# A change to a kernel

A Trainium2 kernel in raw Bass. Each change is traced through the code before it is run; then its result is given, and at the end why.

## The inputs

The reference program's inputs, by name, type and shape:

~~~text
x: float32 [8, 512, 2048]
itok_B_4_50: int32 [8]
itok_B_0_23: int32 [8]
L0_cond_A: float32 [64, 2048, 16]
L0_cond_B: float32 [64, 16, 2048]
L1_cond_W: float32 [2048, 2048]
L1_cond_b: float32 [2048]
L1_cond_lora_As: float32 [32, 2048, 16]
L1_cond_lora_Bs: float32 [32, 16, 2048]
~~~

## The kernel

This version passes the check below.

~~~python
from contextlib import ExitStack
import concourse.bass as bass
from concourse import mybir
F32 = mybir.dt.float32
F32R = mybir.dt.float32r
I32 = mybir.dt.int32
ALU = mybir.AluOpType
ACT = mybir.ActivationFunctionType
P = 128
NB = 8
T = 512
D = 2048
C = D // P
R = 16
REP = P // R
Q = 4
QC = C // Q
SCALE1 = 32.0 / R
XG = 2
XSLOTS = 4
DMA = 16
X_PAIRS = (0, 2)
Y_PAIRS = (3, 7)
PAIRS = C // 2
def build(nc, x, ids0, ids1, a0, b0, w, bias, a1, b1, out):
    with ExitStack() as ctx:
        def sb(name, shape, dt):
            return ctx.enter_context(nc.sbuf_tensor(name, shape, dt))
        def bank(name):
            return ctx.enter_context(nc.psum_tensor(name, [P, T], F32))
        def sem(name):
            return ctx.enter_context(nc.semaphore(name))
        act_hi = [sb(f"act_hi{i}", [P, C, T], F32R) for i in range(2)]
        act_lo = [sb(f"act_lo{i}", [P, C, T], F32R) for i in range(2)]
        x_stage = sb("x_stage", [P, XSLOTS, XG, T], F32)
        y_sum = sb("y_sum", [P, 2, T], F32)
        w_raw = [sb(f"w_raw{i}", [P, C + 1, P], F32) for i in range(2)]
        w_hi = sb("w_hi", [P, C + 1, P], F32R)
        w_lo = sb("w_lo", [P, C, P], F32R)
        down_raw = sb("down_raw", [P, C, R], F32)
        down = sb("down", [P, C, 4, 2, R], F32R)
        up0_raw = sb("up0_raw", [P, D], F32)
        up0 = sb("up0", [P, 2, P], F32R)
        rank0 = sb("rank0", [P, T], F32R)
        rank1 = [sb(f"rank1_{i}", [P, T], F32R) for i in range(2)]
        out_stage = [sb(f"out_stage{i}", [P, T], F32) for i in range(2)]
        bias_sb = sb("bias_sb", [P, C], F32)
        ids_sb = sb("ids_sb", [1, 2, NB], I32)
        acc = [bank(f"acc{i}") for i in range(2)]
        up_ps = [bank(f"up_ps{i}") for i in range(2)]
        down_ps = bank("down_ps")
        ids_loaded = sem("ids_loaded")
        bias_loaded = sem("bias_loaded")
        w_loaded = [sem(f"w_loaded{i}") for i in range(2)]
        x_loaded = [sem(f"x_loaded{i}") for i in range(XSLOTS)]
        down_loaded = sem("down_loaded")
        up0_loaded = sem("up0_loaded")
        w_hi_ready = sem("w_hi_ready")
        w_ready = sem("w_ready")
        quarter_done = sem("quarter_done")
        out_part = sem("out_part")
        out_ready = sem("out_ready")
        out_stored = [sem(f"out_stored{i}") for i in range(2)]
        x_hi_ready = sem("x_hi_ready")
        x_ready = sem("x_ready")
        down_hi_ready = sem("down_hi_ready")
        down_ready = sem("down_ready")
        down_done = sem("down_done")
        rank_hi_ready = sem("rank_hi_ready")
        rank_ready = sem("rank_ready")
        up0_hi_ready = sem("up0_hi_ready")
        up0_ready = sem("up0_ready")
        up0_done = sem("up0_done")
        y_part = sem("y_part")
        y_sum_ready = sem("y_sum_ready")
        y_hi_ready = sem("y_hi_ready")
        y_ready = sem("y_ready")
        block = ctx.enter_context(nc.Block())
        def f32(ap):
            return ap.bitcast(F32)
        def batches(eng, batch):
            with eng.Fori(0, NB // 2 - 1) as i:
                batch(2 * i, 0, True)
                batch(2 * i + 1, 1, True)
            batch(NB - 2, 0, True)
            batch(NB - 1, 1, False)
        @block.sync
        def _(sp):
            def load_w(n, o, s, k, first=False):
                if not first:
                    sp.wait_ge(w_ready, Q * (2 * k + s - 1))
                sp.dma_start(w_raw[s][:, 0:C, :],
                             w[bass.ds(o, 1)].rearrange("u p c f -> (u p) c f")).then_inc(w_loaded[s], DMA)
                a = sp.value_load(ids_sb[0:1, 1, bass.ds(n, 1)], min_val=0, max_val=b1.shape[0] - 1)
                sp.dma_start(
                    w_raw[s][:, C, :],
                    b1[bass.ds(a, 1), bass.ds(o, 1)].rearrange("u v r f -> (u v) r f")
                    .broadcast_to([REP, R, P])).then_inc(w_loaded[s], DMA)
            def load_x(m, g, first=False):
                if not first:
                    sp.wait_ge(x_ready, C * m + XG * (g - XSLOTS + 1))
                sp.dma_start(x_stage[:, g % XSLOTS], x[bass.ds(m, 1), :, XG * g:XG * (g + 1)]
                             .rearrange("u p c t -> (u p) c t")).then_inc(x_loaded[g % XSLOTS], DMA)
            def load_down(m, layer, first=False):
                table = (b0, a1)[layer]
                a = sp.value_load(ids_sb[0:1, layer, bass.ds(m, 1)], min_val=0, max_val=table.shape[0] - 1)
                if not first:
                    sp.wait_ge(down_ready, 2 * m + layer)
                sp.dma_start(down_raw[:, :, :], table[bass.ds(a, 1)].rearrange("u p c r -> (u p) c r"))\
                  .then_inc(down_loaded, DMA)
            def load_up0(m, first=False):
                a = sp.value_load(ids_sb[0:1, 0, bass.ds(m, 1)], min_val=0, max_val=a0.shape[0] - 1)
                if not first:
                    sp.wait_ge(up0_ready, PAIRS * m)
                sp.dma_start(up0_raw[:, :], a0[bass.ds(a, 1)].broadcast_to([REP, R, D]))\
                  .then_inc(up0_loaded, DMA)
            sp.dma_start(ids_sb[:, 0, :], ids0).then_inc(ids_loaded, DMA)
            sp.dma_start(ids_sb[:, 1, :], ids1).then_inc(ids_loaded, DMA)
            for g in range(XSLOTS):
                load_x(0, g, first=True)
            sp.wait_ge(ids_loaded, 2 * DMA)
            load_down(0, 0, first=True)
            load_up0(0, first=True)
            for g in range(XSLOTS, C // XG):
                load_x(0, g)
            load_w(0, 0, 0, 0, first=True)
            load_w(0, 1, 1, 0, first=True)
            load_down(0, 1)
            sp.dma_start(bias_sb[:, :], bias).then_inc(bias_loaded, DMA)
            for g in range(2):
                load_x(1, g)
            def batch(n, par, ahead):
                m = n + 1
                def pair(j, x_groups=((), ()), fresh=False):
                    for s in range(2):
                        if fresh:
                            if ahead:
                                load_w(m, s, s, PAIRS * m)
                        else:
                            load_w(n, 2 * (j + 1) + s, s, PAIRS * n + j + 1)
                        for g in x_groups[s]:
                            load_x(m, g)
                if ahead:
                    load_down(m, 0)
                    load_up0(m)
                    pair(0, ((2, 3), (4, 5)))
                    pair(1, ((6, 7), ()))
                    pair(2)
                    load_down(m, 1)
                    with sp.Fori(Y_PAIRS[0], Y_PAIRS[1]) as j:
                        pair(j)
                else:
                    with sp.Fori(0, PAIRS - 1) as j:
                        pair(j)
                if not ahead:
                    return
                pair(PAIRS - 1, fresh=True)
                if isinstance(n, int):
                    return
                for g in range(2):
                    load_x(n + 2, g)
            batches(sp, batch)
        @block.tensor
        def _(pe):
            def multiply_quarter(t, q, par):
                s = t[1]
                for c in range(QC * q, QC * (q + 1)):
                    pe.matmul(acc[s][:, :], w_hi[:, c, :], act_hi[par][:, c, :], start=(c == 0), stop=False)
                    pe.matmul(acc[s][:, :], w_hi[:, c, :], act_lo[par][:, c, :], start=False, stop=False)
                    mm = pe.matmul(acc[s][:, :], w_lo[:, c, :], act_hi[par][:, c, :],
                                   start=False, stop=(c == C - 1))
                mm.then_inc(quarter_done, 1)
            def step(n, o, s, par, between=None):
                t = C * n + o
                pe.wait_ge(out_part, t + 1)
                for q in range(Q):
                    pe.wait_ge(w_ready, Q * t + q + 1)
                    if q == Q - 1:
                        pe.wait_ge(rank_ready, 2 * n + 2)
                        pe.matmul(acc[s][:, :], w_hi[:, C, :], rank1[par][:, :], start=False, stop=False)
                    multiply_quarter((t, s), q, par)
                    if q == 1 and between:
                        between()
            def down_project(m, layer, par):
                pe.wait_ge(down_ready, 2 * m + layer + 1)
                for c in range(C):
                    if c % QC == 0:
                        pe.wait_ge((x_ready, y_ready)[layer], C * m + c + QC)
                    weights = down[:, c, :, :, :].rearrange("p g h r -> p (g h r)")
                    pe.matmul(down_ps[:, :], weights, act_hi[par][:, c, :], start=(c == 0), stop=False)
                    mm = pe.matmul(down_ps[:, :], weights, act_lo[par][:, c, :], start=False, stop=(c == C - 1))
                mm.then_inc(down_done, 1)
            def up_project(m, k, first=False):
                pe.wait_ge(rank_ready, 2 * m + 1)
                pe.wait_ge(up0_ready, PAIRS * m + k + 1)
                if not first:
                    pe.wait_ge(y_part, C * m + 2 * k)
                for i in range(2):
                    pe.matmul(up_ps[i][:, :], up0[:, i, :], rank0[:, :], start=True, stop=True)\
                      .then_inc(up0_done, 1)
            down_project(0, 0, 0)
            up_project(0, 0, first=True)
            with pe.Fori(1, PAIRS) as k:
                up_project(0, k)
            down_project(0, 1, 0)
            def batch(n, par, ahead):
                m = n + 1
                def pair(j, ups=False):
                    for s in range(2):
                        up = (lambda: up_project(m, 2 * (j - Y_PAIRS[0]) + s)) if ups else None
                        step(n, 2 * j + s, s, par, up)
                def steps_around(j, layer):
                    step(n, 2 * j, 0, par)
                    down_project(m, layer, 1 - par)
                    step(n, 2 * j + 1, 1, par)
                if ahead:
                    with pe.Fori(*X_PAIRS) as j:
                        pair(j)
                    steps_around(2, 0)
                    with pe.Fori(*Y_PAIRS) as j:
                        pair(j, ups=True)
                    steps_around(7, 1)
                else:
                    with pe.Fori(0, PAIRS) as j:
                        pair(j)
            batches(pe, batch)
        @block.scalar
        def _(act):
            def split_w(q, s, k):
                if q == 0:
                    act.wait_ge(w_loaded[s], 2 * DMA * (k + 1))
                end = QC * (q + 1) + (q == Q - 1)
                act.activation(w_hi[:, QC * q:end, :], w_raw[s][:, QC * q:end, :], ACT.Copy)\
                   .then_inc(w_hi_ready, 1)
            def step(n, j, s, auxiliary=(), last=False):
                o = 2 * j + s
                t = C * n + o
                for q in range(Q):
                    if not last:
                        act.wait_ge(quarter_done, Q * t + q + 1)
                        split_w(q, 1 - s, PAIRS * n + j + s)
                    if q < len(auxiliary) and auxiliary[q]:
                        auxiliary[q]()
                act.wait_ge(out_ready, t + 1)
                act.dma_start(out[bass.ds(n, 1), bass.ds(o, 1)].rearrange("u v p t -> (u v p) t"),
                              out_stage[s][:, :]).then_inc(out_stored[s], DMA)
            def split_down(m, layer, first=False):
                d = 2 * m + layer
                act.wait_ge(down_loaded, DMA * (d + 1))
                if not first:
                    act.wait_ge(down_done, d)
                for g in range(4):
                    ins = act.activation(down[:, :, g, 0, :], down_raw[:, :, :], ACT.Copy)
                ins.then_inc(down_hi_ready, 1)
            def split_x(m, c, slot, i, k, par):
                act.wait_ge(x_loaded[slot], DMA * (k + 1))
                act.activation(act_hi[par][:, bass.ds(c, 1), :].rearrange("p u t -> p (u t)"),
                               x_stage[:, slot, i, :], ACT.Copy).then_inc(x_hi_ready, 1)
            def split_rank(m, layer, par):
                dst = (rank0, rank1[par])[layer]
                act.wait_ge(down_done, 2 * m + layer + 1)
                act.activation(dst[:, :], down_ps[:, :], ACT.Copy, scale=(1.0, SCALE1)[layer])\
                   .then_inc(rank_hi_ready, 1)
            def split_up0(m, k, first=False):
                act.wait_ge(up0_loaded, DMA * (m + 1))
                if not first:
                    act.wait_ge(up0_done, C * m + 2 * k)
                act.activation(up0[:, :, :].rearrange("p c f -> p (c f)"),
                               up0_raw[:, bass.ds(2 * P * k, 2 * P)], ACT.Copy).then_inc(up0_hi_ready, 1)
            def split_y(m, k, par):
                for i in range(2):
                    act.wait_ge(y_sum_ready, C * m + 2 * k + i + 1)
                    act.activation(act_hi[par][:, bass.ds(2 * k + i, 1), :].rearrange("p u t -> p (u t)"),
                                   y_sum[:, i, :], ACT.Copy).then_inc(y_hi_ready, 1)
            for s in range(2):
                act.sem_inc(out_stored[s], DMA)
            split_down(0, 0, first=True)
            for c in range(C):
                split_x(0, c, c // XG % XSLOTS, c % XG, c // XG // XSLOTS, 0)
            split_rank(0, 0, 0)
            split_down(0, 1)
            split_up0(0, 0, first=True)
            split_y(0, 0, 0)
            with act.Fori(1, PAIRS) as k:
                split_up0(0, k)
                split_y(0, k, 0)
            for q in range(Q):
                split_w(q, 0, 0)
            split_rank(0, 1, 0)
            def batch(n, par, ahead):
                m, new = n + 1, 1 - par
                loads = C // XG // XSLOTS
                def pair(j, aux=None, last=False):
                    work = aux or (lambda s: ())
                    step(n, j, 0, work(0))
                    step(n, j, 1, work(1), last)
                def x_work(j):
                    def of_step(s):
                        return [(lambda i=i: split_x(m, 8 * j + 4 * s + i,
                                                     2 * s + i // XG, i % XG, loads * m + j, new))
                                for i in range(4)]
                    return of_step
                def y_work(j):
                    def of_step(s):
                        k = 2 * (j - Y_PAIRS[0]) + s
                        return [lambda: split_up0(m, k), None, lambda: split_y(m, k, new)]
                    return of_step
                if not ahead:
                    with act.Fori(0, PAIRS - 1) as j:
                        pair(j)
                    pair(PAIRS - 1, last=True)
                    return
                split_down(m, 0)
                with act.Fori(*X_PAIRS) as j:
                    pair(j, x_work(j))
                step(n, 2, 0)
                split_rank(m, 0, new)
                step(n, 2, 1, (lambda: split_down(m, 1),))
                with act.Fori(*Y_PAIRS) as j:
                    pair(j, y_work(j))
                step(n, 7, 0)
                split_rank(m, 1, new)
                step(n, 7, 1)
            batches(act, batch)
            for s in range(2):
                act.wait_ge(out_stored[s], DMA * (NB * PAIRS + 1))
        @block.vector
        def _(dve):
            def split_w(t, q, s):
                dve.wait_ge(w_hi_ready, Q * t + q + 1)
                if q == Q - 1:
                    for g in (1, 3):
                        rows = slice(32 * g, 32 * (g + 1))
                        dve.tensor_tensor(w_hi[rows, C, :], w_raw[s][rows, C, :], f32(w_hi[rows, C, :]),
                                          ALU.subtract)
                cs = slice(QC * q, QC * (q + 1))
                dve.tensor_tensor(w_lo[:, cs, :], w_raw[s][:, cs, :], f32(w_hi[:, cs, :]), ALU.subtract)\
                   .then_inc(w_ready, 1)
            def half(tile, par, c):
                return tile[par][:, bass.ds(c, 1), :].rearrange("p u t -> p (u t)")
            def finish(n, j, s, par):
                o = 2 * j + s
                t = C * n + o
                dve.wait_ge(quarter_done, Q * (t + 1))
                dve.wait_ge(out_stored[s], DMA * (PAIRS * n + j + 1))
                dve.scalar_tensor_tensor(out=out_stage[s][:, :], in0=acc[s][:, :],
                                         scalar=bias_sb[:, bass.ds(o, 1)], in1=f32(half(act_hi, par, o)),
                                         op0=ALU.add, op1=ALU.add).then_inc(out_part, 1)
                dve.wait_ge(out_part, t + 3)
                dve.tensor_tensor(out_stage[s][:, :], out_stage[s][:, :], f32(half(act_lo, par, o)), ALU.add)\
                   .then_inc(out_ready, 1)
            def step(n, j, s, par, auxiliary=(), last=False):
                t = C * n + 2 * j + s
                for q in range(Q):
                    if not last:
                        split_w(t + 1, q, 1 - s)
                    if q < len(auxiliary) and auxiliary[q]:
                        auxiliary[q]()
                finish(n, j, s, par)
            def split_down(m, layer):
                dve.wait_ge(down_hi_ready, 2 * m + layer + 1)
                for g in range(4):
                    ins = dve.tensor_tensor(down[:, :, g, 1, :], down_raw[:, :, :], f32(down[:, :, g, 0, :]),
                                            ALU.subtract)
                ins.then_inc(down_ready, 1)
            def split_x(m, c, slot, i, par):
                dve.wait_ge(x_hi_ready, C * m + c + 1)
                dve.tensor_tensor(half(act_lo, par, c), x_stage[:, slot, i, :], f32(half(act_hi, par, c)), ALU.subtract)\
                   .then_inc(x_ready, 1)
            def split_rank(m, layer, par):
                dst = (rank0, rank1[par])[layer][P // 2:P, :]
                dve.wait_ge(rank_hi_ready, 2 * m + layer + 1)
                dve.scalar_tensor_tensor(out=dst, in0=down_ps[P // 2:P, :], scalar=(1.0, SCALE1)[layer],
                                         in1=f32(dst), op0=ALU.mult, op1=ALU.subtract)\
                   .then_inc(rank_ready, 1)
            def split_up0(m, k):
                dve.wait_ge(up0_hi_ready, PAIRS * m + k + 1)
                for g in (1, 3):
                    rows = slice(32 * g, 32 * (g + 1))
                    win = up0[rows, :, :].rearrange("p c f -> p (c f)")
                    ins = dve.tensor_tensor(win, up0_raw[rows, bass.ds(2 * P * k, 2 * P)], f32(win),
                                            ALU.subtract)
                ins.then_inc(up0_ready, 1)
            def sum_y(m, k, par):
                for i in range(2):
                    dve.wait_ge(up0_done, C * m + 2 * k + i + 1)
                    dve.tensor_tensor(y_sum[:, i, :], up_ps[i][:, :], f32(half(act_hi, par, 2 * k + i)),
                                      ALU.add).then_inc(y_part, 1)
                for i in range(2):
                    dve.wait_ge(y_part, C * m + 2 * k + i + 1)
                    dve.tensor_tensor(y_sum[:, i, :], y_sum[:, i, :], f32(half(act_lo, par, 2 * k + i)),
                                      ALU.add).then_inc(y_sum_ready, 1)
            def split_y(m, k, par):
                for i in range(2):
                    c = 2 * k + i
                    dve.wait_ge(y_hi_ready, C * m + c + 1)
                    dve.tensor_tensor(half(act_lo, par, c), y_sum[:, i, :], f32(half(act_hi, par, c)),
                                      ALU.subtract).then_inc(y_ready, 1)
            dve.sem_inc(out_part, 2)
            split_down(0, 0)
            for c in range(C):
                split_x(0, c, c // XG % XSLOTS, c % XG, 0)
            split_rank(0, 0, 0)
            split_down(0, 1)
            with dve.Fori(0, PAIRS) as k:
                split_up0(0, k)
                sum_y(0, k, 0)
                split_y(0, k, 0)
            for q in range(Q):
                split_w(0, q, 0)
            split_rank(0, 1, 0)
            dve.wait_ge(bias_loaded, DMA)
            def batch(n, par, ahead):
                m, new = n + 1, 1 - par
                def pair(j, aux=None, last=False):
                    work = aux or (lambda s: ())
                    step(n, j, 0, par, work(0))
                    step(n, j, 1, par, work(1), last)
                def x_work(j):
                    return lambda s: [(lambda i=i: split_x(m, 8 * j + 4 * s + i, 2 * s + i // XG, i % XG, new))
                                      for i in range(4)]
                def y_work(j):
                    def of_step(s):
                        k = 2 * (j - Y_PAIRS[0]) + s
                        return [lambda: split_up0(m, k), None, lambda: sum_y(m, k, new),
                                lambda: split_y(m, k, new)]
                    return of_step
                if not ahead:
                    with dve.Fori(0, PAIRS - 1) as j:
                        pair(j)
                    pair(PAIRS - 1, last=True)
                    return
                split_down(m, 0)
                with dve.Fori(*X_PAIRS) as j:
                    pair(j, x_work(j))
                step(n, 2, 0, par)
                split_rank(m, 0, new)
                step(n, 2, 1, par, (lambda: split_down(m, 1),))
                with dve.Fori(*Y_PAIRS) as j:
                    pair(j, y_work(j))
                step(n, 7, 0, par)
                split_rank(m, 1, new)
                step(n, 7, 1, par)
            batches(dve, batch)
def kernel(x, itok_B_4_50, itok_B_0_23, L0_cond_A, L0_cond_B, L1_cond_W, L1_cond_b,
           L1_cond_lora_As, L1_cond_lora_Bs):
    import numpy as np
    import concourse.bacc as bacc
    from concourse.bass_utils import run_bass_kernel_spmd
    def laid(a, shape, order):
        return np.ascontiguousarray(np.asarray(a).reshape(shape).transpose(order))
    n0, n1 = L0_cond_A.shape[0], L1_cond_lora_As.shape[0]
    arrays = {
        "x": laid(x, (NB, T, C, P), (0, 3, 2, 1)),
        "ids0": laid(itok_B_4_50, (1, NB), (0, 1)),
        "ids1": laid(itok_B_0_23, (1, NB), (0, 1)),
        "a0": laid(L0_cond_A, (n0, D, R), (0, 2, 1)),
        "b0": laid(L0_cond_B, (n0, R, C, P), (0, 3, 2, 1)),
        "w": laid(L1_cond_W, (C, P, C, P), (0, 3, 2, 1)),
        "bias": laid(L1_cond_b, (C, P), (1, 0)),
        "a1": laid(L1_cond_lora_As, (n1, C, P, R), (0, 2, 1, 3)),
        "b1": laid(L1_cond_lora_Bs, (n1, R, C, P), (0, 2, 1, 3)),
    }
    nc = bacc.Bacc("TRN2", target_bir_lowering=False, num_devices=1, dynamic_dma_scratch_size=1024)
    aps = [nc.dram_tensor(name, a.shape, mybir.dt.from_np(a.dtype), kind="ExternalInput").ap()
           for name, a in arrays.items()]
    out = nc.dram_tensor("out", (NB, C, P, T), F32, kind="ExternalOutput").ap()
    build(nc, *aps, out)
    got = run_bass_kernel_spmd(nc, [arrays], core_ids=[0]).results[0]["out"]
    return np.ascontiguousarray(got.transpose(0, 3, 1, 2)).reshape(NB, T, D)
~~~

## The check

Each version is built for the chip and then run in the instruction-level simulator with its race detector on. The run must end, and the outputs must be finite and agree with the reference within bounds. A version can fail by a data race, a semaphore race, a deadlock, NaN or inf, wrong values, a read of memory that it has not written, or a refusal by the build. The simulator fills memory that was never written with NaN and refuses most reads of bytes that still belong to an earlier tile.

## Change 1, to the kernel above

~~~diff
--- before.py
+++ after.py
@@ -19,10 +19,10 @@
 XG = 2
 XSLOTS = 4
 DMA = 16
-X_PAIRS = (0, 2)
-Y_PAIRS = (3, 7)
+X_PAIRS = 2
+Y_PAIR = 3
 PAIRS = C // 2
-def build(nc, x, ids0, ids1, a0, b0, w, bias, a1, b1, out):
+def build(nc, x, ids0, ids1, a0, b0, w, bias, a1, b1, eye, out):
     with ExitStack() as ctx:
         def sb(name, shape, dt):
             return ctx.enter_context(nc.sbuf_tensor(name, shape, dt))
@@ -40,7 +40,9 @@
         down_raw = sb("down_raw", [P, C, R], F32)
         down = sb("down", [P, C, 4, 2, R], F32R)
         up0_raw = sb("up0_raw", [P, D], F32)
-        up0 = sb("up0", [P, 2, P], F32R)
+        up0 = sb("up0", [P, 2, 2, P], F32R)
+        identity_raw = sb("identity_raw", [P, P], F32)
+        identity = sb("identity", [P, P], F32R)
         rank0 = sb("rank0", [P, T], F32R)
         rank1 = [sb(f"rank1_{i}", [P, T], F32R) for i in range(2)]
         out_stage = [sb(f"out_stage{i}", [P, T], F32) for i in range(2)]
@@ -51,6 +53,7 @@
         down_ps = bank("down_ps")
         ids_loaded = sem("ids_loaded")
         bias_loaded = sem("bias_loaded")
+        identity_loaded = sem("identity_loaded")
         w_loaded = [sem(f"w_loaded{i}") for i in range(2)]
         x_loaded = [sem(f"x_loaded{i}") for i in range(XSLOTS)]
         down_loaded = sem("down_loaded")
@@ -101,6 +104,11 @@
                     sp.wait_ge(x_ready, C * m + XG * (g - XSLOTS + 1))
                 sp.dma_start(x_stage[:, g % XSLOTS], x[bass.ds(m, 1), :, XG * g:XG * (g + 1)]
                              .rearrange("u p c t -> (u p) c t")).then_inc(x_loaded[g % XSLOTS], DMA)
+            def store(n, j, s):
+                o = 2 * j + s
+                sp.wait_ge(out_ready, C * n + o + 1)
+                sp.dma_start(out[bass.ds(n, 1), bass.ds(o, 1)].rearrange("u v p t -> (u v p) t"),
+                             out_stage[s][:, :]).then_inc(out_stored[s], DMA)
             def load_down(m, layer, first=False):
                 table = (b0, a1)[layer]
                 a = sp.value_load(ids_sb[0:1, layer, bass.ds(m, 1)], min_val=0, max_val=table.shape[0] - 1)
@@ -118,6 +126,7 @@
             sp.dma_start(ids_sb[:, 1, :], ids1).then_inc(ids_loaded, DMA)
             for g in range(XSLOTS):
                 load_x(0, g, first=True)
+            sp.dma_start(identity_raw[:, :], eye).then_inc(identity_loaded, DMA)
             sp.wait_ge(ids_loaded, 2 * DMA)
             load_down(0, 0, first=True)
             load_up0(0, first=True)
@@ -133,13 +142,13 @@
                 m = n + 1
                 def pair(j, x_groups=((), ()), fresh=False):
                     for s in range(2):
-                        if fresh:
-                            if ahead:
-                                load_w(m, s, s, PAIRS * m)
-                        else:
+                        if not fresh:
                             load_w(n, 2 * (j + 1) + s, s, PAIRS * n + j + 1)
+                        elif ahead:
+                            load_w(m, s, s, PAIRS * m)
                         for g in x_groups[s]:
                             load_x(m, g)
+                        store(n, j, s)
                 if ahead:
                     load_down(m, 0)
                     load_up0(m)
@@ -147,19 +156,21 @@
                     pair(1, ((6, 7), ()))
                     pair(2)
                     load_down(m, 1)
-                    with sp.Fori(Y_PAIRS[0], Y_PAIRS[1]) as j:
+                    with sp.Fori(Y_PAIR, PAIRS - 1) as j:
                         pair(j)
                 else:
                     with sp.Fori(0, PAIRS - 1) as j:
                         pair(j)
-                if not ahead:
-                    return
                 pair(PAIRS - 1, fresh=True)
                 if isinstance(n, int):
                     return
                 for g in range(2):
                     load_x(n + 2, g)
+            for s in range(2):
+                sp.sem_inc(out_stored[s], DMA)
             batches(sp, batch)
+            for s in range(2):
+                sp.wait_ge(out_stored[s], DMA * (NB * PAIRS + 1))
         @block.tensor
         def _(pe):
             def multiply_quarter(t, q, par):
@@ -190,35 +201,50 @@
                     pe.matmul(down_ps[:, :], weights, act_hi[par][:, c, :], start=(c == 0), stop=False)
                     mm = pe.matmul(down_ps[:, :], weights, act_lo[par][:, c, :], start=False, stop=(c == C - 1))
                 mm.then_inc(down_done, 1)
-            def up_project(m, k, first=False):
+            def up_project(m, i, s):
+                k = 2 * i + s
                 pe.wait_ge(rank_ready, 2 * m + 1)
                 pe.wait_ge(up0_ready, PAIRS * m + k + 1)
-                if not first:
-                    pe.wait_ge(y_part, C * m + 2 * k)
-                for i in range(2):
-                    pe.matmul(up_ps[i][:, :], up0[:, i, :], rank0[:, :], start=True, stop=True)\
+                pe.wait_ge(y_part, C * m + 2 * k)
+                for u in range(2):
+                    pe.matmul(up_ps[u][:, :], up0[:, s, u, :], rank0[:, :], start=True, stop=True)\
                       .then_inc(up0_done, 1)
+            def first_up_project(i, s, first=False):
+                k = 2 * i + s
+                pe.wait_ge(rank_ready, 1)
+                pe.wait_ge(up0_ready, k + 1)
+                if not first:
+                    pe.wait_ge(y_ready, 2 * (k - 1))
+                for u in range(2):
+                    ps = (up_ps, acc)[s][u]
+                    pe.matmul(ps[:, :], up0[:, s, u, :], rank0[:, :], start=True, stop=False)
+                    for half in (act_lo, act_hi):
+                        mm = pe.matmul(ps[:, :], identity[:, :], half[0][:, bass.ds(2 * k + u, 1), :]
+                                       .rearrange("p u t -> p (u t)"), start=False, stop=(half is act_hi))
+                    mm.then_inc(up0_done, 1)
             down_project(0, 0, 0)
-            up_project(0, 0, first=True)
-            with pe.Fori(1, PAIRS) as k:
-                up_project(0, k)
+            for s in range(2):
+                first_up_project(0, s, first=True)
+            with pe.Fori(1, PAIRS // 2) as i:
+                for s in range(2):
+                    first_up_project(i, s)
             down_project(0, 1, 0)
             def batch(n, par, ahead):
                 m = n + 1
-                def pair(j, ups=False):
+                def pair(j, window=None):
                     for s in range(2):
-                        up = (lambda: up_project(m, 2 * (j - Y_PAIRS[0]) + s)) if ups else None
+                        up = None if window is None else lambda: up_project(m, window, s)
                         step(n, 2 * j + s, s, par, up)
                 def steps_around(j, layer):
                     step(n, 2 * j, 0, par)
                     down_project(m, layer, 1 - par)
                     step(n, 2 * j + 1, 1, par)
                 if ahead:
-                    with pe.Fori(*X_PAIRS) as j:
+                    with pe.Fori(0, X_PAIRS) as j:
                         pair(j)
                     steps_around(2, 0)
-                    with pe.Fori(*Y_PAIRS) as j:
-                        pair(j, ups=True)
+                    with pe.Fori(0, PAIRS // 2) as i:
+                        pair(Y_PAIR + i, window=i)
                     steps_around(7, 1)
                 else:
                     with pe.Fori(0, PAIRS) as j:
@@ -236,14 +262,11 @@
                 o = 2 * j + s
                 t = C * n + o
                 for q in range(Q):
+                    if q < len(auxiliary) and auxiliary[q]:
+                        auxiliary[q]()
                     if not last:
                         act.wait_ge(quarter_done, Q * t + q + 1)
                         split_w(q, 1 - s, PAIRS * n + j + s)
-                    if q < len(auxiliary) and auxiliary[q]:
-                        auxiliary[q]()
-                act.wait_ge(out_ready, t + 1)
-                act.dma_start(out[bass.ds(n, 1), bass.ds(o, 1)].rearrange("u v p t -> (u v p) t"),
-                              out_stage[s][:, :]).then_inc(out_stored[s], DMA)
             def split_down(m, layer, first=False):
                 d = 2 * m + layer
                 act.wait_ge(down_loaded, DMA * (d + 1))
@@ -261,29 +284,40 @@
                 act.wait_ge(down_done, 2 * m + layer + 1)
                 act.activation(dst[:, :], down_ps[:, :], ACT.Copy, scale=(1.0, SCALE1)[layer])\
                    .then_inc(rank_hi_ready, 1)
-            def split_up0(m, k, first=False):
+            def split_up0(m, i, s, first=False):
+                k = 2 * i + s
                 act.wait_ge(up0_loaded, DMA * (m + 1))
                 if not first:
-                    act.wait_ge(up0_done, C * m + 2 * k)
-                act.activation(up0[:, :, :].rearrange("p c f -> p (c f)"),
+                    act.wait_ge(up0_done, C * m + 2 * (k - 1))
+                act.activation(up0[:, s, :, :].rearrange("p c f -> p (c f)"),
                                up0_raw[:, bass.ds(2 * P * k, 2 * P)], ACT.Copy).then_inc(up0_hi_ready, 1)
-            def split_y(m, k, par):
-                for i in range(2):
-                    act.wait_ge(y_sum_ready, C * m + 2 * k + i + 1)
-                    act.activation(act_hi[par][:, bass.ds(2 * k + i, 1), :].rearrange("p u t -> p (u t)"),
-                                   y_sum[:, i, :], ACT.Copy).then_inc(y_hi_ready, 1)
-            for s in range(2):
-                act.sem_inc(out_stored[s], DMA)
+            def split_y(m, i, s, par):
+                for u in range(2):
+                    c = 4 * i + 2 * s + u
+                    act.wait_ge(y_sum_ready, C * (m - 1) + c + 1)
+                    act.activation(act_hi[par][:, bass.ds(c, 1), :].rearrange("p u t -> p (u t)"),
+                                   y_sum[:, u, :], ACT.Copy).then_inc(y_hi_ready, 1)
+            def first_split_y(i, s):
+                for u in range(2):
+                    c = 4 * i + 2 * s + u
+                    act.wait_ge(up0_done, c + 1)
+                    act.activation(act_hi[0][:, bass.ds(c, 1), :].rearrange("p u t -> p (u t)"),
+                                   (up_ps, acc)[s][u][:, :], ACT.Copy).then_inc(y_hi_ready, 1)
             split_down(0, 0, first=True)
             for c in range(C):
                 split_x(0, c, c // XG % XSLOTS, c % XG, c // XG // XSLOTS, 0)
             split_rank(0, 0, 0)
             split_down(0, 1)
-            split_up0(0, 0, first=True)
-            split_y(0, 0, 0)
-            with act.Fori(1, PAIRS) as k:
-                split_up0(0, k)
-                split_y(0, k, 0)
+            act.wait_ge(identity_loaded, DMA)
+            act.activation(identity[:, :], identity_raw[:, :], ACT.Copy)
+            for s in range(2):
+                split_up0(0, 0, s, first=True)
+            for s in range(2):
+                first_split_y(0, s)
+            with act.Fori(1, PAIRS // 2) as i:
+                for s in range(2):
+                    split_up0(0, i, s)
+                    first_split_y(i, s)
             for q in range(Q):
                 split_w(q, 0, 0)
             split_rank(0, 1, 0)
@@ -300,10 +334,9 @@
                                                      2 * s + i // XG, i % XG, loads * m + j, new))
                                 for i in range(4)]
                     return of_step
-                def y_work(j):
+                def y_work(i):
                     def of_step(s):
-                        k = 2 * (j - Y_PAIRS[0]) + s
-                        return [lambda: split_up0(m, k), None, lambda: split_y(m, k, new)]
+                        return [lambda: split_up0(m, i, s), None, None, lambda: split_y(m, i, s, new)]
                     return of_step
                 if not ahead:
                     with act.Fori(0, PAIRS - 1) as j:
@@ -311,19 +344,17 @@
                     pair(PAIRS - 1, last=True)
                     return
                 split_down(m, 0)
-                with act.Fori(*X_PAIRS) as j:
+                with act.Fori(0, X_PAIRS) as j:
                     pair(j, x_work(j))
                 step(n, 2, 0)
                 split_rank(m, 0, new)
                 step(n, 2, 1, (lambda: split_down(m, 1),))
-                with act.Fori(*Y_PAIRS) as j:
-                    pair(j, y_work(j))
+                with act.Fori(0, PAIRS // 2) as i:
+                    pair(Y_PAIR + i, y_work(i))
                 step(n, 7, 0)
                 split_rank(m, 1, new)
                 step(n, 7, 1)
             batches(act, batch)
-            for s in range(2):
-                act.wait_ge(out_stored[s], DMA * (NB * PAIRS + 1))
         @block.vector
         def _(dve):
             def split_w(t, q, s):
@@ -352,10 +383,10 @@
             def step(n, j, s, par, auxiliary=(), last=False):
                 t = C * n + 2 * j + s
                 for q in range(Q):
+                    if q < len(auxiliary) and auxiliary[q]:
+                        auxiliary[q]()
                     if not last:
                         split_w(t + 1, q, 1 - s)
-                    if q < len(auxiliary) and auxiliary[q]:
-                        auxiliary[q]()
                 finish(n, j, s, par)
             def split_down(m, layer):
                 dve.wait_ge(down_hi_ready, 2 * m + layer + 1)
@@ -373,39 +404,53 @@
                 dve.scalar_tensor_tensor(out=dst, in0=down_ps[P // 2:P, :], scalar=(1.0, SCALE1)[layer],
                                          in1=f32(dst), op0=ALU.mult, op1=ALU.subtract)\
                    .then_inc(rank_ready, 1)
-            def split_up0(m, k):
+            def split_up0(m, i, s):
+                k = 2 * i + s
                 dve.wait_ge(up0_hi_ready, PAIRS * m + k + 1)
                 for g in (1, 3):
                     rows = slice(32 * g, 32 * (g + 1))
-                    win = up0[rows, :, :].rearrange("p c f -> p (c f)")
+                    win = up0[rows, s, :, :].rearrange("p c f -> p (c f)")
                     ins = dve.tensor_tensor(win, up0_raw[rows, bass.ds(2 * P * k, 2 * P)], f32(win),
                                             ALU.subtract)
                 ins.then_inc(up0_ready, 1)
-            def sum_y(m, k, par):
-                for i in range(2):
-                    dve.wait_ge(up0_done, C * m + 2 * k + i + 1)
-                    dve.tensor_tensor(y_sum[:, i, :], up_ps[i][:, :], f32(half(act_hi, par, 2 * k + i)),
+            def sum_y(m, i, s, par):
+                for u in range(2):
+                    c = 4 * i + 2 * s + u
+                    dve.wait_ge(up0_done, C * m + c + 1)
+                    dve.tensor_tensor(y_sum[:, u, :], up_ps[u][:, :], f32(half(act_hi, par, c)),
                                       ALU.add).then_inc(y_part, 1)
-                for i in range(2):
-                    dve.wait_ge(y_part, C * m + 2 * k + i + 1)
-                    dve.tensor_tensor(y_sum[:, i, :], y_sum[:, i, :], f32(half(act_lo, par, 2 * k + i)),
+                for u in range(2):
+                    c = 4 * i + 2 * s + u
+                    dve.wait_ge(y_part, C * m + c + 1)
+                    dve.tensor_tensor(y_sum[:, u, :], y_sum[:, u, :], f32(half(act_lo, par, c)),
                                       ALU.add).then_inc(y_sum_ready, 1)
-            def split_y(m, k, par):
-                for i in range(2):
-                    c = 2 * k + i
+            def split_y(m, i, s, par):
+                for u in range(2):
+                    c = 4 * i + 2 * s + u
                     dve.wait_ge(y_hi_ready, C * m + c + 1)
-                    dve.tensor_tensor(half(act_lo, par, c), y_sum[:, i, :], f32(half(act_hi, par, c)),
+                    dve.tensor_tensor(half(act_lo, par, c), y_sum[:, u, :], f32(half(act_hi, par, c)),
+                                      ALU.subtract).then_inc(y_ready, 1)
+            def first_split_y(i, s):
+                for u in range(2):
+                    c = 4 * i + 2 * s + u
+                    dve.wait_ge(y_hi_ready, c + 1)
+                    dve.tensor_tensor(half(act_lo, 0, c), (up_ps, acc)[s][u][:, :], f32(half(act_hi, 0, c)),
                                       ALU.subtract).then_inc(y_ready, 1)
             dve.sem_inc(out_part, 2)
+            dve.sem_inc(y_part, C)
             split_down(0, 0)
             for c in range(C):
                 split_x(0, c, c // XG % XSLOTS, c % XG, 0)
             split_rank(0, 0, 0)
             split_down(0, 1)
-            with dve.Fori(0, PAIRS) as k:
-                split_up0(0, k)
-                sum_y(0, k, 0)
-                split_y(0, k, 0)
+            for s in range(2):
+                split_up0(0, 0, s)
+            for s in range(2):
+                first_split_y(0, s)
+            with dve.Fori(1, PAIRS // 2) as i:
+                for s in range(2):
+                    split_up0(0, i, s)
+                    first_split_y(i, s)
             for q in range(Q):
                 split_w(0, q, 0)
             split_rank(0, 1, 0)
@@ -419,11 +464,10 @@
                 def x_work(j):
                     return lambda s: [(lambda i=i: split_x(m, 8 * j + 4 * s + i, 2 * s + i // XG, i % XG, new))
                                       for i in range(4)]
-                def y_work(j):
+                def y_work(i):
                     def of_step(s):
-                        k = 2 * (j - Y_PAIRS[0]) + s
-                        return [lambda: split_up0(m, k), None, lambda: sum_y(m, k, new),
-                                lambda: split_y(m, k, new)]
+                        return [lambda: split_up0(m, i, s), None, lambda: sum_y(m, i, s, new),
+                                lambda: split_y(m, i, s, new)]
                     return of_step
                 if not ahead:
                     with dve.Fori(0, PAIRS - 1) as j:
@@ -431,13 +475,13 @@
                     pair(PAIRS - 1, last=True)
                     return
                 split_down(m, 0)
-                with dve.Fori(*X_PAIRS) as j:
+                with dve.Fori(0, X_PAIRS) as j:
                     pair(j, x_work(j))
                 step(n, 2, 0, par)
                 split_rank(m, 0, new)
                 step(n, 2, 1, par, (lambda: split_down(m, 1),))
-                with dve.Fori(*Y_PAIRS) as j:
-                    pair(j, y_work(j))
+                with dve.Fori(0, PAIRS // 2) as i:
+                    pair(Y_PAIR + i, y_work(i))
                 step(n, 7, 0, par)
                 split_rank(m, 1, new)
                 step(n, 7, 1, par)
@@ -460,6 +504,7 @@
         "bias": laid(L1_cond_b, (C, P), (1, 0)),
         "a1": laid(L1_cond_lora_As, (n1, C, P, R), (0, 2, 1, 3)),
         "b1": laid(L1_cond_lora_Bs, (n1, R, C, P), (0, 2, 1, 3)),
+        "eye": np.eye(P, dtype=np.float32),
     }
     nc = bacc.Bacc("TRN2", target_bir_lowering=False, num_devices=1, dynamic_dma_scratch_size=1024)
     aps = [nc.dram_tensor(name, a.shape, mybir.dt.from_np(a.dtype), kind="ExternalInput").ap()
~~~

### Trace

1. The hunks in order.
   - Constants: `X_PAIRS = 2`, `Y_PAIR = 3`; `build` takes `eye`.
   - SBUF: `up0` becomes [P, 2, 2, P]; `identity_raw` and `identity` are new, as is semaphore `identity_loaded`.
   - SP: `store(n, j, s)` is added and called at the end of each `s` trip of `pair`; the identity DMA, two `sem_inc` and the final waits on `out_stored` move in.
   - PE: `up_project(m, i, s)` and `first_up_project`, which uses `up_ps` and `acc` and adds act_lo and act_hi through `identity`.
   - ACT: auxiliaries run before `split_w`; the output DMA is removed; `split_up0`, `split_y` and `first_split_y` take (i, s).
   - DVE: the same reordering; new `sum_y`, `split_y`, `first_split_y`; `dve.sem_inc(y_part, C)`.
   - Host: `eye` array.

2. Space per partition. act 131072, x_stage 16384, y_sum 4096, w_raw 17408, w_hi 8704, w_lo 8192, down_raw 1024, down 8192, up0_raw 8192, up0 2048, identities 1024, ranks 6144, out_stage 4096, small tiles about 128. The sum is 216704. The 224 KiB partition less `dynamic_dma_scratch_size=1024` leaves 228352, so it fits. PSUM keeps five banks.

3. Who writes `identity` before PE reads it? SP loads `identity_raw`; ACT does `act.wait_ge(identity_loaded, DMA)` and then the Copy, which carries no increment. The next ACT instruction is `split_up0(0, 0, 0)`, which increments `up0_hi_ready`; DVE then raises `up0_ready`, on which PE waits with `k + 1`. The Trainium skill on PSUM and engine queues calls the ScalarE queue strict FIFO, so the later instruction's increment covers the Copy. Ones and zeros survive the F32R rounding.

4. The prologue slots of `up0`. k=0 and k=1 use slots 0 and 1 without a wait. k=2 waits `up0_done` >= 2, raised by both matmul groups of k=0, the last reader of slot 0. k=7 waits 12, reached by the end of k=5. At m=1, k=0 the wait is 14, the end of k=6 in the prologue. Each matches the last user of its slot.

5. Prologue banks. k even uses `up_ps`, k odd uses `acc`. For k=2, PE waits `y_ready` >= 2, so DVE has read both banks of k=0, and ACT before it by `y_hi_ready`. k=7 waits 12, covering k=5. Flags are start on the up matmul, then two accumulating matmuls, stop on the last: one group per bank. ACT overwrites act_hi[0][c] only after `up0_done` >= c+1, placed on the last reader of that c; DVE follows with act_lo after `y_hi_ready`. Before batch 0 touches `acc`, `down_project(0, 1, 0)` waits `y_ready` up to 16. Closed.

6. Counts left at an offset. `y_part` starts at 16 through `sem_inc`, and the first `sum_y` is at m=1: PE waits 16 for k=0, 18 for k=1, and 32 for m=2. DVE's own wait is 16+c+1. `y_sum_ready` starts at 0, and ACT waits `C * (m - 1) + c + 1`, giving 1 for the first. Both agree.

7. `out_stored`. SP adds 16 to each at the start, before the batches. DVE's first `finish` needs 16. Its next write of slot 0 needs 32, the completed store of t=0. One store is in flight per semaphore, so the full 16 means landed data.

8. Does SP, now waiting for `out_ready` inside `pair`, hold back loads that a step needs? Take n=0, j=0. At s=0 SP waits `w_ready` >= 4 and loads w t=2, loads x groups 2 and 3 of batch 1, then waits `out_ready` >= 1. Step t=0 needs w t=1, loaded in the prologue, and x groups 0 and 1, also loaded. So t=0 finishes. At s=1 SP loads w t=3 and groups 4 and 5, then waits for 2; step t=1 needs w t=2 and groups 2 and 3, already issued.

9. j=1: SP loads w t=4 and groups 6 and 7 (waits `x_ready` 16+6 and 16+8, met in step 1), then waits `out_ready` >= 3. Step t=2 needs w t=3 and groups 4 and 5; step t=3 needs w t=4 and groups 6 and 7. All are issued before the store that precedes them.

10. j=2 on SP, n=0, m=1. `pair(2)` issues w t=6, waits `out_ready` >= 5 and stores, issues w t=7, then `store(0, 2, 1)` executes `sp.wait_ge(out_ready, C * n + o + 1)` with o=5, so >= 6. Only after it comes `load_down(m, 1)`, whose line still stands after `pair(2)`. Who needs that load?

11. ACT at this point runs `step(n, 2, 1, (lambda: split_down(m, 1),))`. With q=0 the auxiliary now comes first: `act.wait_ge(down_loaded, DMA * (d + 1))` with d=3, so 64. Issued so far are layers (0,0), (0,1), (1,0), which total 48. ACT therefore waits for the load behind SP's store wait.

12. DVE at `step(n, 2, 1, par, (lambda: split_down(m, 1),))` waits at q=0 for `down_hi_ready` >= 4, which only ACT's `split_down(1, 1)` can raise after 3. `finish(0, 2, 1)`, the only source of the sixth `out_ready`, stands after this loop. Thus SP waits for DVE, DVE waits for ACT, and ACT waits for a DMA behind SP's wait. Each queue runs in program order and nothing else increments `down_loaded`. Even with the auxiliary after `split_w`, `finish` would follow it, so the cycle comes from placing the store in SP's `pair`, not from the reordering. The removed ACT-side store left SP without this wait.

13. Remaining places. In `pair(7, fresh=True)` w for t=16m and 16m+1 is loaded before each matching store, and `load_down(m, 0)` follows the store of t=16n+15, whose step has no auxiliary; ACT's `split_down(m, 0)` comes afterwards in its own order. The Y loop's auxiliary needs only `up0_raw`, loaded at the batch start. PE's closure reads `window` and `s` while the trip is current. These hold.

14. Weighing: the prologue rewrite is ordered, counts agree and space fits. The cycle in steps 10 to 12 is met on every schedule in batch 0 at t=5, before any other suspect point. The forecast is that SP, ACT and DVE stop there, with PE stopping soon after for lack of `w_ready`.

Verdict before the run: it deadlocks (chance of passing: 2 in 100).

### Result

The version deadlocked.

~~~text
DeadlockException: Deadlock detected!
simulate(): machine quiescent with 33 timeline(s) still parked — deadlock:
  core 0 I-2067: parked on SemWait { wait: SyncWait { sync_type: semaphore, id: 112, ant_name: Some("w_ready"), wait_mode: sem_ge_reg, wait_value: None, wait_reg: Some("PE_tmp_2064") }, receive_overhead_ns: 29 }
  core 0 I-4212: parked on SemWait { wait: SyncWait { sync_type: semaphore, id: 109, ant_name: Some("down_loaded"), wait_mode: sem_ge_reg, wait_value: None, wait_reg: Some("Activation_tmp_4209") }, receive_overhead_ns: 4 }
  core 0 I-5776: parked on SemWait { wait: SyncWait { sync_type: semaphore, id: 120, ant_name: Some("down_hi_ready"), wait_mode: sem_ge_reg, wait_value: None, wait_reg: Some("DVE_tmp_5773") }, receive_overhead_ns: 7 }
~~~

## Trying a fix

Steps 10 to 12 found it: ACT is parked on `down_loaded`, DVE on `down_hi_ready`, PE on `w_ready`. The layer 1 load must be issued before SP waits for the sixth `out_ready`. Placing it ahead of `pair(2)` keeps both the stores and the auxiliary order.

~~~diff
--- before.py
+++ after.py
@@ -155,6 +155,6 @@
                     pair(0, ((2, 3), (4, 5)))
                     pair(1, ((6, 7), ()))
+                    load_down(m, 1)
                     pair(2)
-                    load_down(m, 1)
                     with sp.Fori(Y_PAIR, PAIRS - 1) as j:
                         pair(j)
~~~

Before `pair(2)` the load waits only for `down_ready` >= 2m+1, raised by DVE's `split_down(m, 0)` at the batch start, after both engines have read `down_raw`. No load of that step stands behind it unmet, and no count or space changes. The remaining risk is a second fault hidden by the early stop, in the later Y loop or at a batch boundary; recounting their waits shows no cycle and no unordered overwrite. Chance of passing: 89 in 100.

The patched version passed the check.

The pass confirms that issuing the layer 1 load ahead of `pair(2)` frees batch 0 and that no later wait in the simulator's run blocks; the patched version was not run on a chip. It cures the fault. The load's own `down_ready` wait is met at the batch's start, and no other place needed mending for the check to pass. The prologue, identity and reordered auxiliaries passed only together; no run tested one alone.

## Why change 1 failed

The deciding rule comes from the code: each engine's stream runs in order, so a load placed behind a wait cannot serve the step that must satisfy that wait, and no other line increments these semaphores.

In the kernel before the change the store was ACT's, after the auxiliary, so SP reached the load without waiting for `out_ready`.

A chip would hang on the same waits (not run); the Trainium skill's page "Debugging Trainium Hangs" lists unsatisfiable semaphore waits as a cause.

The trace in hindsight. The forecast was right, and by the real cause. Steps 10 to 12 decided it, and step 14's PE stop on `w_ready` also matches.

Step 13 is false in one place: "`load_down(m, 0)` follows the store of t=16n+15". With m = n + 1 it stands at the head of batch n, after the store of t=16n-1. The conclusion drawn there still holds by the code.

The first result settled the cycle, and the run stopped there. The patched version keeps every other line of the change, so its pass bears out the space, counts and ordering of steps 2 to 9, and the later batches and output values, all in the simulator only and not one by one.

To carry over. When a wait is placed in a stream that issues loads, as here with a store moved from another engine, list each load that stands after that wait and check whether the step that must satisfy the wait needs one of them, directly or through another engine.
